# A change to a kernel

A Trainium2 kernel in raw Bass. Each change is traced through the code before it is run; then its result is given, and at the end why.

## The kernel

This version passes the check below. Parts that the changes do not touch are left out, as marked.

~~~python
from contextlib import ExitStack
import concourse.bass as bass
import numpy as np
from concourse import mybir
ALU = mybir.AluOpType
ACT = mybir.ActivationFunctionType
F32 = mybir.dt.float32
F32R = mybir.dt.float32r
AX_X = mybir.AxisListType.X
P = 128
B, NQ, DIM = 2, 64, 256
TOK = B * NQ
NCTX, CTX = 1024, 512
KT = DIM // P
CT = CTX // P
KEYT = NCTX // P
H0, DH0 = 16, 64
INNER = H0 * DH0
PAIRS = H0 // 2
HA = 4
F, E = 1024, 8
FT = F // P
H1, DH1 = 16, 16
DIN, DST, NH, HD = 512, 128, 8, 64
CONV, TAPS = DIN + 2 * DST, 4
CHT = CONV // P
PAD = NQ + TAPS - 1
POOL, SD, RETDIM = 50, 64, 16
QUARTERS = [(hf, k) for hf in range(2) for k in range(KT)]
XM = [(part, hf, k) for hf in range(2) for part in range(2) for k in range(KT)]
XM_BANK = (1, 7, 2, 3, 6, 0, 1, 7)
XM_AT = [[XM.index((part, hf, k)) for hf, k in QUARTERS] for part in range(2)]
GIVEN_MOE = 7
UNIT = 2048
TERMS = ((0, 0), (0, 1), (1, 0))
UNITS = (["wq", "wk0", "wk1", "wv0", "wv1", "wout", "att", "f1b"] + [f"f1e{e}" for e in range(E)]
         + ["f2b"] + [f"f2e{e}" for e in range(E)] + ["xat", "mb1", "mb2", "mb3"]
         + [f"m1e{e}" for e in range(E)] + [f"m2e{e}" for e in range(E)])
SPLIT = [u for u in UNITS if u[:3] in ("f1e", "f2b", "f2e", "m1e", "m2e")]
RELEASE = {u: n + 1 for n, u in enumerate([u for u in UNITS if u not in SPLIT])}
HALF, SLOTS = UNIT // 2, 4
MOE0 = 2 * SPLIT.index("m1e0")
def half_of(u, n):
    return 2 * SPLIT.index(u) + n
def _made_by(maker_of, p):
    maker = maker_of(p)
    return maker, 1 + sum(1 for q in range(p) if maker_of(q) == maker)
def hi_maker(p):
    return "gpsimd" if MOE0 <= p < MOE0 + SLOTS else "scalar"
def lo_maker(p):
    return "gpsimd" if hi_maker(p) == "gpsimd" or (p % 4 == 3 and p > SLOTS) else "vector"
def slot_free(p):
    if p < SLOTS:
        return "units_used", RELEASE["wout" if p < 2 else "att"]
    return half_used(p - SLOTS)
def hi_done(p):
    maker, n = _made_by(hi_maker, p)
    return "hi_by_" + maker, n
def lo_done(p):
    maker, n = _made_by(lo_maker, p)
    return "lo_by_" + maker, n
def half_used(p):
    u = SPLIT[p // 2]
    if u[1] == "2" and p % 2:
        e = -1 if u == "f2b" else int(u[3:])
        return "y_ps", e + 2 if u[0] == "f" else E + 2 + e + 1
    return "w_used", 1 + sum(1 for q in range(p) if not (SPLIT[q // 2][1] == "2" and q % 2))
NR, NA, NB, NC = 4, 5, 3, 4
ROWS_OF = [(jp, kh) for jp in range(2) for kh in range(2)]
SELF_BANK = ((4, 6), (7, 5))
CONST = {}
COLS = {}
VECS = {}
def _lay(table, items):
    at = 0
    for name, n in items:
        table[name] = (at, at + n)
        at += n
    return at
NCONST = _lay(CONST, [("ident", P), ("neghalf", 1), ("ones", P), ("same", P), ("causal", P), ("tie", P), ("neg", P),
                      ("hmask", 8), ("dec", E), ("fold", NQ), ("headof", 2), ("sum4", 2 * 32),
                      ("ownhead", 32)])
NCOLS = _lay(COLS, [("gate_b1", KT), ("conv_w", CHT * TAPS), ("conv_b", CHT), ("nk", 1), ("gw2", KT * E),
                    ("wr", KT * E), ("D", DIN // P), ("gnorm_w", DIN // P)])
NVECS = _lay(VECS, [("ln_scale", DIM), ("ln_bias", DIM), ("ln_g", DIM), ("ln_b", DIM), ("bo", DIM),
# ... lines 86 to 88 left out
NROWS = F + DIM
N_RSQRT, RSQRT_QK, RSQRT_PAIR = 9, 3, 6
ROWT = B * PAIRS
GROUPS = ROWT // 2
CHUNKS, CHUNK = 16, 1024
TURN = PAIRS
SPLIT_BEHIND = {0: (4, 5), 1: (6,), 2: (7,), TURN + 1: (12, 13), TURN + 2: (14, 15)}
SPLIT_IN_OP = (8, 9, 10, 11)
STAGE = (0, 1, 2, 3, 0, 1, 4, 0, 1, 4, 0, 5, 1, 4, 0, 5)
QK_SET = (2, 1, 3, 2, 3, 2, 3, 3)
QK_AFTER = {j: 1 + max(i for i in range(j) if QK_SET[i] == QK_SET[j]) for j in range(3, PAIRS)}
LATE_KEYS = {r: r - 4 for r in range(4, 4 + PAIRS)}
def plan_places():
    last, plan = {}, []
    def put(unit, place, after=None):
        need = []
        before = last.get(place)
        if before in SPLIT:
            need += [lo_done(half_of(before, n)) for n in range(2)]
        count = max(RELEASE.get(before, 0), RELEASE.get(after, 0))
        if count:
            need.append(("units_used", count))
        last[place] = unit
        plan.append((unit, place, need))
# ... lines 113 to 121 left out
        put(unit, place, after="wout" if n < len(cycle) else None)
# ... lines 123 to 127 left out
PLAN = plan_places()
PLACE = {unit: place for unit, place, _ in PLAN}
LANDED = {unit: 16 * sum(1 for _, q, _ in PLAN[:n + 1] if q == place) for n, (unit, place, _) in enumerate(PLAN)}
def bc(ap, axis, n):
    shape = list(ap.shape)
    shape.insert(axis, n)
    return ap.unsqueeze(axis).to_broadcast(shape)
def cut(base, at, *free):
    n = 1
    for f in free:
        n *= f
    ap = base[:, at:at + n]
    if len(free) == 1:
        return ap
    axes = "abcd"[:len(free)]
    return ap.rearrange(f"p ({' '.join(axes)}) -> p {' '.join(axes)}", **dict(zip(axes, free)))
ONCE = {
# ... lines 145 to 158 left out
def perceiver_kernel(nc, x_in, ctx_in, ctxT_in, units_in, const_in, cols_in, vecs_in, rows_in, gate_in, out):
    with ExitStack() as stack:
        def sb(name, *free):
            return stack.enter_context(nc.sbuf_tensor(name, [P, *free], F32))
        names = {}
        def ev(name):
            if name not in names:
                names[name] = stack.enter_context(nc.semaphore(name))
            return names[name]
        ticked = {kind: [] for kind in ONCE}
        def made(name):
            kind = next(k for k, results in ONCE.items() if name in results)
            return ev(kind), ONCE[kind].index(name) + 1
        def tick(name):
            kind = next(k for k, results in ONCE.items() if name in results)
            ticked[kind].append(name)
            assert ticked[kind] == ONCE[kind][:len(ticked[kind])], "ONCE is not in the program's order"
            return ev(kind), 1
        with ExitStack() as pairs:
            def pair(name, *free):
                return [pairs.enter_context(nc.sbuf_tensor(name + half, [P, *free], F32R)) for half in ("_hi", "_lo")]
            CXT = pair("ctx_turned", CT, NCTX)
            CXN = pair("ctx_split", KEYT, CTX)
            QP = pair("q_keys", CT, PAIRS, P)
            PT = pair("probs_turned", KEYT, 2 * P)
        ctxmem = sb("ctxmem", 8 * UNIT)
        KEYS = cut(ctxmem, 0, B, 4, NCTX // 2)
        ctxN = cut(ctxmem, B * KT * NCTX, B, KEYT, DIM)
        arena = sb("arena", NA * UNIT)
        with ExitStack() as pairs:
            acts = pairs.enter_context(nc.sbuf_tensor("acts", [P, 3 * UNIT], F32R))
        scr = sb("scr", 3 * UNIT)
        with ExitStack() as pairs:
            WH, WL23, WL01 = [pairs.enter_context(nc.sbuf_tensor(name, [P, n, HALF], F32R))
# ... lines 193 to 206 left out
        def c_(name):
            return const[:, CONST[name][0]:CONST[name][1]]
        def p_(name):
            return cols[:, COLS[name][0]:COLS[name][1]]
        def v_(name):
            return vecs[:, VECS[name][0]:VECS[name][1]]
        def unit(name):
            n = PLACE[name]
            if n < NR:
                return fixed[:, n * UNIT:(n + 1) * UNIT]
            if n < NR + NA:
                return arena[:, (n - NR) * UNIT:(n - NR + 1) * UNIT]
            n = (n - NR - NA + NC) % (NB + NC)
            return ctxmem[:, n * UNIT:(n + 1) * UNIT]
        ident = c_("ident")
        cw = p_("conv_w").rearrange("p (t k) -> p t k", t=CHT)
        W = [stack.enter_context(nc.psum_tensor(f"W{n}", [P, 1024], F32)) for n in range(4)]
        def bank(n):
            return W[n // 2][:, 512 * (n % 2):512 * (n % 2) + 512]
# ... lines 226 to 238 left out
        gtok = cut(small, 160, E + 1)
# ... lines 240 to 247 left out
        rl, req, mask = (cut(small, 176 + 8 * n, E) for n in range(3))
        rmax, rsel, rneg, rz, gate = (cut(small, 304 + n, 1) for n in range(5))
# ... lines 250 to 257 left out
        QF = cut(work, 0, PAIRS, TOK)
        NVL = cut(vsb, 0, 2, DH0)
        DW = [cut(hn, P * n, 2, NQ) for n in range(2)]
        gatew = cut(pbuf, 4096, KT, DIM)
        QK, QKT, PA = cut(scr, 0, 512), cut(scr, 512, 4, TOK), cut(scr, 1024, HA, TOK)
        SA, PTA, SQ = cut(scr, 1536, HA, NQ), cut(scr, 1792, HA, TOK), cut(scr, 2304, 512)
        XS = [cut(acts, UNIT * n, E, KT, TOK) for n in range(2)]
        UTS = [cut(acts, 2 * UNIT + F * n, FT, TOK) for n in range(2)]
        HNS = [cut(acts, 2 * UNIT + F + DIM * n, DIM) for n in range(2)]
        DM = cut(acts, 2 * UNIT, E * TOK)
        U = cut(work, 0, F)
        HG, HM, GT = cut(pbuf, 0, KT, TOK), cut(pbuf, 256, KT, B * E), cut(pbuf, 304, TOK)
        MASKT = cut(pbuf, 0, TOK)
        def w_slot(part, p):
            n = p % SLOTS
            return WH[:, n, :] if part == 0 else (WL01[:, n, :] if n < 2 else WL23[:, n - 2, :])
        def half_in(p):
            return unit(SPLIT[p // 2])[:, (p % 2) * HALF:(p % 2 + 1) * HALF]
        QZ = cut(scr, 0, 4, B, 2, NQ)
        WDUP = cut(scr, 2048, KT, 2, 4, P)
        PT1 = [cut(scr, 2048 + 1152 * n, 9, TOK) for n in range(2)]
        SELF, K1 = cut(scr, 4352, B, PAIRS, NQ), cut(scr, 5376, 4, TOK)
        PV = cut(ctxmem, (NB + NC) * UNIT, ROWT, P)
# ... lines 281 to 283 left out
        XC, TH = cut(scr, 1600, CHT, TOK), cut(scr, 2368, CHT * TOK)
        ZS, ZT, ZW = cut(scr, 3136, DIN), cut(scr, 3648, DIN), cut(scr, 4160, DIN)
        DTX, Y2, GM = cut(scr, 4672, DIN), cut(scr, 5184, DIN), cut(scr, 5696, TOK)
        DX = cut(scr, 0, DIN)
        EX, MT = cut(pbuf, 0, NH, TOK), cut(pbuf, 1024, NH, TOK)
        YA, YGT, YSQ = cut(pbuf, 2048, DIN), cut(pbuf, 2560, 4, TOK), cut(scr, 3648, DIN)
        PQ, KM, VM = cut(pbuf, 3072, 2, TOK), cut(pbuf, 3328, TOK), cut(pbuf, 3456, DIM)
        SCB, SCT, CMP, CMP2, KEEP, KEEPS = (cut(pbuf, 3712 + P * n, P) for n in range(6))
        LG, PEN, PM, PMT = (cut(work, P * n, P) for n in range(4))
        RET, RETT = cut(work, 512, DIM), cut(work, 768, KT, TOK)
        GTH, G1 = cut(scr, 832, DIM), cut(scr, 1088, DIM)
        uses67 = []
        for g in range(GROUPS):
            uses67 += [("op_sb", CT * g + c) for c in range(CT)] + [("oT_sb", g)]
        def bank67(kind, n):
            return bank(6 + uses67.index((kind, n)) % 2)
        def q_keys(j, b):
            return W[QK_SET[j]][:, :].rearrange("p (h c b q) -> p c h b q", h=2, c=CT, b=B)[:, :, :, b, :]
        def q_raw(j):
            at = PLACE["wq" if j < PAIRS // 2 else "wk0"] * UNIT + (j % (PAIRS // 2)) * CT * P
            return cut(fixed, at, CT, 2, NQ)
        def q_split(part, j):
            return QP[part][:, :, j, :].rearrange("p c (h q) -> p c h q", h=2)
        def chunk_of(n, part):
            k = n % 4
            return CXT[part][:, k, :] if n % 8 < 4 else CXN[part][:, 2 * k:2 * k + 2, :]
        def chunk_in(n):
            return (ev(f"first_chunk{n}"), 16) if n < 4 else (ev(f"chunk{STAGE[n]}"), 16 * STAGE[4:n + 1].count(STAGE[n]))
        def stage_of(n):
            st = stage[STAGE[n]]
            return st if n % 8 < 4 else st.rearrange("p (t c) -> p t c", t=2)
        def chunk_src(n):
            b, k = n // 8, n % 4
            return ctxT_in[b, k * P:(k + 1) * P] if n % 8 < 4 else \
                ctx_in[b, 2 * k * P:2 * (k + 1) * P].rearrange("(t p) c -> p t c", p=P)
        def f32(ap):
            return ap.bitcast(F32)
        block = stack.enter_context(nc.Block())
        @block.sync
        def _(sync):
            sync.dma_start(x[:, :], x_in).then_inc(ev("x_in"), 16)
            first = CONST["ones"][0]
            sync.dma_start(const[:, 0:first], const_in[:, 0:first]).then_inc(ev("const_in"), 16)
            def load(n):
                name, place, waits = PLAN[n]
                for sem, count in waits:
                    sync.wait_ge(ev(sem), count)
                sync.dma_start(unit(name), units_in[UNITS.index(name)]).then_inc(ev(f"place{place}"), 16)
            def load_first(n):
                sync.dma_start(stage_of(n), chunk_src(n)).then_inc(chunk_in(n)[0], 16)
            def load_keys(half, done):
                part = slice(half * HALF, (half + 1) * HALF)
                sync.dma_start(unit("wk0")[:, part], units_in[UNITS.index("wk0")][:, part]).then_inc(ev(done), 16)
            load(0)
            load_first(0)
            load_keys(0, "wk0_first")
            for n in range(1, 4):
                load_first(n)
            load_keys(1, f"place{PLACE['wk0']}")
            load(2)
            sync.dma_start(const[:, first:], const_in[:, first:]).then_inc(ev("const2_in"), 16)
            sync.wait_ge(ev("ctx_lo"), 4)
            for n in range(3, len(PLAN)):
                load(n)
                if PLAN[n][0] == "f2e0":
                    for b in range(B):
                        for jp, kh in ROWS_OF:
                            at = 64 * jp + 32 * kh
                            src = ctxT_in[b, 0:DIM, kh * 512:(kh + 1) * 512].rearrange("(m j p) k -> j p m k", j=2, p=32)
                            sync.dma_start(KEYS[at:at + 32, b], src[jp]).then_inc(ev("ctxT_in"), 16)
                        sync.dma_start(ctxN[:, b], ctx_in[b, :, DIM:].rearrange("(t p) c -> p t c", p=P))\
                            .then_inc(ev("ctxN_in"), 16)
                if PLAN[n][0] == "xat":
                    sync.wait_ge(ev("y_ps"), 1)
                    sync.dma_start(bias_rows[0:E, :], rows_in[E + 1:2 * E + 1, :]).then_inc(ev("rows2_in"), 16)
            sync.wait_ge(ev("y_used"), 2 * (E + 1))
            sync.dma_start(out, x[:, :]).then_inc(ev("stored"), 16)
            sync.wait_ge(ev("stored"), 16)
        @block.gpsimd
        def _(pool):
            def load_chunk(n):
                before = [m for m in range(n) if STAGE[m] == STAGE[n]]
                if before:
                    pool.wait_ge(ev("ctx_lo"), before[-1] + 1)
                if STAGE[n] == 5 and not before:
                    pool.wait_ge(ev("qp_ps"), PAIRS)
                pool.dma_start(stage_of(n), chunk_src(n)).then_inc(chunk_in(n)[0], 16)
            def keep_w(part, p):
                if part == 0:
                    u = SPLIT[p // 2]
                    pool.wait_ge(ev(f"place{PLACE[u]}"), LANDED[u])
                    pool.wait_ge(ev(slot_free(p)[0]), slot_free(p)[1])
                    pool.tensor_copy(w_slot(0, p), half_in(p)).then_inc(ev(hi_done(p)[0]), 1)
                else:
                    pool.wait_ge(ev(hi_done(p)[0]), hi_done(p)[1])
                    pool.tensor_tensor(w_slot(1, p), half_in(p), f32(w_slot(0, p)), ALU.subtract)\
                        .then_inc(ev(lo_done(p)[0]), 1)
            pool.wait_ge(ev("const_in"), 16)
            for n in range(N_RSQRT):
                pool.wait_ge(ev("var_ready"), n + 1)
                src, dst, wide = {RSQRT_QK: (ssq, rqk, 8), RSQRT_PAIR: (ve2, rstd2, 2)}.get(n, (ve, rstd, 1))
                pool.tensor_tensor(dst, src, c_("neghalf").to_broadcast([P, wide]), ALU.pow)\
                    .then_inc(ev("rstd_ready"), 1)
                if n == 0:
                    pool.dma_start(cols[:, :], cols_in).then_inc(ev("cols_in"), 16)
                    for k in range(4, CHUNKS):
                        load_chunk(k)
                        if k == 7:
                            pool.dma_start(vecs[:, :], vecs_in.partition_broadcast(P)).then_inc(ev("vecs_in"), 16)
                            pool.dma_start(bias_rows[0:E + 1, :], rows_in[0:E + 1, :]).then_inc(ev("rows_in"), 16)
                            pool.dma_start(gatew, gate_in).then_inc(ev("gatew_in"), 16)
                if n == 1:
                    pool.memset(PA, 0.0).then_inc(ev("pa_zero"), 1)
                if n == 4:
                    for p in range(SLOTS, MOE0):
                        if lo_maker(p) == "gpsimd":
                            keep_w(1, p)
                if n == 5:
                    for m in range(4):
                        pool.memset(probs1[:, m, NCTX + NQ * (1 - m % 2):NCTX + NQ * (2 - m % 2)], 0.0)\
                            .then_inc(ev("pads_zero"), 1)
                    for p in range(MOE0, MOE0 + SLOTS):
                        keep_w(0, p)
                        keep_w(1, p)
                if n == 6:
                    pool.memset(XP[:, :, :, 0:TAPS - 1], 0.0).then_inc(ev("xp_zero"), 1)
                if n == N_RSQRT - 1:
                    for p in range(MOE0 + SLOTS, 2 * len(SPLIT)):
                        if lo_maker(p) == "gpsimd":
                            keep_w(1, p)
        @block.scalar
        def _(act):
            turned = [0]
            def keep_xT(ps):
                turned[0] += 1
                act.wait_ge(ev("xT_ps"), turned[0])
                act.copy(xT[:, :, :], ps[:, 0:DIM].rearrange("p (k t) -> p k t", k=KT)).then_inc(ev("xT_sb"), 1)
            def keep_w_hi(u, halves=(0, 1)):
                for p in [half_of(u, n) for n in halves]:
                    act.wait_ge(ev(f"place{PLACE[u]}"), LANDED[u])
                    act.wait_ge(ev(slot_free(p)[0]), slot_free(p)[1])
                    act.copy(w_slot(0, p), half_in(p)).then_inc(ev(hi_done(p)[0]), 1)
            def hidden(n, func):
                for hf in range(2):
                    if hf == 0:
                        act.wait_ge(ev("pre_ps"), n + 1)
                    else:
                        last = half_used(half_of(("f1e", "m1e")[n] + str(E - 1), 1))
                        act.wait_ge(ev(last[0]), last[1])
                    act.activation(U[:, hf * 512:(hf + 1) * 512], bank(4 + hf), func).then_inc(ev("u_ready"), 1)
                for hf in range(2):
                    act.wait_ge(ev("uT_ps"), 2 * n + hf + 1)
                    act.copy(UTS[0][:, 4 * hf:4 * hf + 4, :], bank(6 + hf).rearrange("p (t m) -> p t m", t=4))\
                        .then_inc(ev("uh_sb"), 1)
            def keep_hi(n):
                act.wait_ge(*chunk_in(n))
                if n == 8:
                    act.wait_ge(ev("sim_done"), TURN)
                if n == 12:
                    act.wait_ge(ev("op_ps"), CT * GROUPS // 2)
                act.copy(chunk_of(n, 0), stage_of(n)).then_inc(ev("ctx_hi"), 1)
# ... lines 445 to 448 left out
            def keep_q(j):
                act.wait_ge(ev("qp_ps"), j + 1)
                act.copy(q_raw(j), q_keys(j, 1)).then_inc(ev("q_raw"), 1)
                act.copy(q_split(0, j), q_keys(j, 0)).then_inc(ev("qh_sb"), 1)
            def keep_first_q():
                act.wait_ge(ev("qp_ps"), 1)
                act.copy(q_split(0, 0), q_keys(0, 0)).then_inc(ev("qh_sb"), 1)
                for n in range(1, 4):
                    keep_hi(n)
                act.wait_ge(ev("ql_sb"), 1)
                act.copy(q_raw(0), q_keys(0, 1)).then_inc(ev("q_raw"), 1)
            def keep_q_hi(j):
                act.wait_ge(ev("sim_done"), j + 1)
                act.wait_ge(ev("q_raw"), j + 1)
                act.copy(q_split(0, j), q_raw(j)).then_inc(ev("qh_sb"), 1)
            def keep_probs_hi(r):
                for c in range(2):
                    act.wait_ge(ev("pt_ps"), 2 * r + c + 1)
                    act.copy(PT[0][:, 4 * c:4 * c + 4, (r % 2) * P:(r % 2 + 1) * P],
                             bank(4 + c).rearrange("p (t m) -> p t m", t=4)).then_inc(ev("ph_sb"), 1)
            def keep_op(g):
                for c in range(CT):
                    act.wait_ge(ev("op_ps"), CT * g + c + 1)
                    if g >= 2 and c == 0:
                        act.wait_ge(ev("oT_ps"), g - 1)
                    if 2 * g + 3 == TURN - 1:
                        keep_hi(SPLIT_IN_OP[c])
                    act.copy(op[g % 2][:, c], bank67("op_sb", CT * g + c)[:, 0:2 * P].rearrange("p (h q) -> p h q", h=4))\
                        .then_inc(ev("op_sb"), 1)
            def softmax0(r):
                act.wait_ge(ev("negm_ready"), r + 1)
                if r >= 2:
                    act.wait_ge(ev("pt_ps"), 2 * (r - 1))
                act.activation(probs0[:, r % 2, :], W[r % 2][:, :], ACT.Exp, bias=negm[:, r:r + 1],
                               accum_out=stat[:, r, 1:2]).then_inc(ev("exp_done"), 1)
                act.activation(stat[:, r, 0:1], null_s[:, r:r + 1], ACT.Exp, bias=negm[:, r:r + 1])\
                    .then_inc(ev("p0_done"), 1)
                act.wait_ge(ev("rinv_ready"), r + 1)
                act.mul(probs0[:, r % 2, :], probs0[:, r % 2, :], rinv0[:, r:r + 1]).then_inc(ev("probs_ready"), 1)
# ... lines 488 to 544 left out
            for k in range(KT):
                w = unit("xat")[:, k * 768:k * 768 + 512].rearrange("p (j d) -> p j d", d=32)
                ins = act.copy(WDUP[:, k].rearrange("p n m (j u d) -> p (n m j) u d", j=2, u=2), bc(w, 2, 2))
            ins.then_inc(*tick("xat_dup"))
            act.activation(z1[:, 0, 0:1], c_("neghalf"), ACT.Exp)
            keep_xT(bank(4))
# ... lines 551 to 639 left out
        def _(dve):
            steps, asked, given = [0], [0], [0]
            def step(ins):
                steps[0] += 1
                ins.then_inc(ev("vector_step"), 1)
                dve.wait_ge(ev("vector_step"), steps[0])
            def rsqrt(ins, meanwhile=None):
                asked[0] += 1
                ins.then_inc(ev("var_ready"), 1)
                if meanwhile:
                    step(meanwhile())
                dve.wait_ge(ev("rstd_ready"), asked[0])
            def twice_normed(v, eps):
                return dve.tensor_scalar(v, mv[:, 1:2], 1.0 + eps, eps * eps, ALU.mult, ALU.add)
            def moments(src):
                step(dve.bn_stats(st6, src))
                step(dve.bn_aggr(mv, st6))
            def norm(src, dst, eps):
                moments(src)
                rsqrt(dve.tensor_scalar(ve, mv[:, 1:2], eps, None, ALU.add))
                return dve.tensor_scalar(dst, src, mv[:, 0:1], rstd, ALU.subtract, ALU.mult)
            def give(ins):
                given[0] += 1
                ins.then_inc(ev("xn_ready"), 1)
            def keep_w_lo(u, halves=(0, 1)):
                for p in [half_of(u, n) for n in halves]:
                    if lo_maker(p) == "vector":
                        dve.wait_ge(ev(hi_done(p)[0]), hi_done(p)[1])
                        dve.tensor_tensor(w_slot(1, p), half_in(p), f32(w_slot(0, p)), ALU.subtract)\
                            .then_inc(ev(lo_done(p)[0]), 1)
            def use_hidden(n):
                for hf in range(2):
                    dve.wait_ge(ev("uh_sb"), 2 * n + hf + 1)
                    dve.tensor_tensor(UTS[1][:, 4 * hf:4 * hf + 4, :], bank(6 + hf).rearrange("p (t m) -> p t m", t=4),
                                      f32(UTS[0][:, 4 * hf:4 * hf + 4, :]), ALU.subtract).then_inc(ev("ul_sb"), 1)
            dve.memset(hn[:, 0:P], 1.0).then_inc(ev("warm_in"), 1)
            dve.wait_ge(ev("x_in"), 16)
            give(norm(x[:, :], xn[:, :], 1e-5))
            def keep_lo(n):
                dve.wait_ge(ev("ctx_hi"), n + 1)
                dve.tensor_tensor(chunk_of(n, 1), stage_of(n), f32(chunk_of(n, 0)), ALU.subtract)\
                    .then_inc(ev("ctx_lo"), 1)
# ... lines 682 to 685 left out
            def keep_q_lo(b, j):
                dve.wait_ge(ev("qh_sb"), b * PAIRS + j + 1)
                dve.tensor_tensor(q_split(1, j), q_raw(j) if b else q_keys(j, 0), f32(q_split(0, j)), ALU.subtract)\
                    .then_inc(ev("ql_sb"), 1)
            def keep_probs_lo(r):
                for c in range(2):
                    dve.wait_ge(ev("ph_sb"), 2 * r + c + 1)
                    at = (slice(None), slice(4 * c, 4 * c + 4), slice((r % 2) * P, (r % 2 + 1) * P))
                    dve.tensor_tensor(PT[1][at], bank(4 + c).rearrange("p (t m) -> p t m", t=4), f32(PT[0][at]),
                                      ALU.subtract).then_inc(ev("pl_sb"), 1)
            def keep_heads(g):
                dve.wait_ge(ev("oT_ps"), g + 1)
                b, j = g // (GROUPS // B), 2 * (g % (GROUPS // B))
                dve.tensor_copy(oT0[:, j:j + 2, b * NQ:(b + 1) * NQ],
                                bank67("oT_sb", g)[:, 0:P].rearrange("p (j q) -> p j q", j=2)).then_inc(ev("oT_sb"), 1)
# ... lines 701 to 718 left out
            def null_probs(g):
                dve.wait_ge(ev("rinv_ready"), 2 * g + 2)
                step(dve.tensor_tensor(w_null[:, 2 * g:2 * g + 2], stat[:, 2 * g:2 * g + 2, 0], rinv0[:, 2 * g:2 * g + 2],
                                       ALU.mult))
                if g >= 2:
                    dve.wait_ge(ev("oT_ps"), g - 1)
                dve.tensor_tensor(DW[g % 2], bc(c_("fold"), 1, 2), bc(w_null[:, 2 * g:2 * g + 2], 2, NQ), ALU.mult)\
                    .then_inc(ev("dw_ready"), 1)
# ... lines 727 to 790 left out
            for b in range(B):
                lo, hi = b * NQ, (b + 1) * NQ
                ins = dve.tensor_tensor(PA[lo:hi, :, lo:hi], SA[lo:hi], bc(srec[lo:hi], 2, NQ), ALU.mult)
            ins.then_inc(*tick("probsA"))
            keep_w_lo("f1e0")
            dve.wait_ge(*made("outA_ps"))
# ... lines 797 to 810 left out
            dve.wait_ge(ev("gmix_ready"), 1)
            dve.tensor_copy(gtok[0:NQ, 0:E], gmix[0:NQ, 0, :]).then_inc(ev("gtok_ready"), 1)
            dve.tensor_copy(gtok[NQ:P, 0:E], gmix[NQ:P, 1, :]).then_inc(ev("gtok_ready"), 1)
            dve.tensor_copy(gtok[:, E:E + 1], c_("ones")[:, 0:1]).then_inc(ev("gtok_ready"), 1)
            for e in range(E):
                for b in range(B):
# ... lines 817 to 820 left out
                if e >= 2:
                    keep_w_lo(f"f1e{e}")
            keep_w_lo("f2b")
            use_hidden(0)
            for n in range(E + 1):
                if n < E:
                    keep_w_lo(f"f2e{n}")
                dve.wait_ge(ev("y_ps"), n + 1)
                if n == 0:
                    dve.tensor_tensor(x[:, :], bank(0)[:, 0:DIM], x[:, :], ALU.add).then_inc(ev("y_used"), 1)
                else:
                    dve.scalar_tensor_tensor(out=x[:, :], in0=bank(n % 4)[:, 0:DIM], scalar=gtok[:, n - 1:n],
                                             in1=x[:, :], op0=ALU.mult, op1=ALU.add).then_inc(ev("y_used"), 1)
                dve.wait_ge(ev("y_used"), n + 1)
            give(norm(x[:, :], hn[:, :], 1e-5))
            step(dve.tensor_tensor(x[:, :], x[:, :], v_("b_proj"), ALU.add))
            step(dve.tensor_reduce(hmask, c_("hmask").rearrange("p (g h) -> p h g", h=2), AX_X, ALU.add))
            dve.wait_ge(*made("q1_ps"))
            for b in range(B):
                q = bank(5).rearrange("p (m t) -> p m t", m=4)[:, :, b * NQ:(b + 1) * NQ]
                dve.tensor_tensor(QZ[:, :, b], bc(q, 2, 2), bc(bc(hmask, 1, 4), 3, NQ), ALU.mult)\
                    .then_inc(ev("qz_ready"), 1)
            for r in range(ROWT + 4):
                if r >= 7 and r % 4 == 3:
                    dve.wait_ge(ev("pv1_ps"), r - 3)
                    dve.tensor_copy(PV[:, r - 7:r - 3, :], bank(6).rearrange("p (r m) -> p r m", r=4))\
                        .then_inc(ev("pv1_sb"), 1)
                if r < ROWT:
# ... lines 849 to 851 left out
                    if r < B:
                        dve.wait_ge(ev("self_ps"), r + 1)
                        own = SELF[:, r].rearrange("p (m j) q -> p m j q", j=2)
                        for jp in range(2):
                            ins = dve.tensor_copy(own[:, :, jp, :],
                                                  bank(SELF_BANK[r][jp])[:, 0:4 * NQ].rearrange("p (m q) -> p m q", m=4))
                        ins.then_inc(ev("self_sb"), 1)
                        dve.wait_ge(ev("self_sb"), r + 1)
                        step(dve.tensor_reduce(selfmax[:, r * PAIRS:(r + 1) * PAIRS], SELF[:, r], AX_X, ALU.max))
# ... lines 861 to 899 left out
            for k in range(TAPS - 1):
# ... lines 901 to 908 left out
                if k == TAPS - 3:
# ... lines 910 to 912 left out
                    dve.tensor_scalar(dtA, dtAn, -1.0, None, ALU.mult).then_inc(*tick("dtA_ready"))
            ins.then_inc(*tick("conv_done"))
            dve.wait_ge(*made("conv_tanh"))
            dve.scalar_tensor_tensor(out=XC.rearrange("p t m -> p (t m)"), in0=TH, scalar=1.0,
# ... lines 917 to 986 left out
            step(dve.tensor_reduce(rsel, req, AX_X, ALU.max))
            dve.tensor_scalar(mask, req, rsel, None, ALU.is_equal).then_inc(*tick("mask_ready"))
            dve.wait_ge(*made("mask_ready"))
            for hf in range(2):
                dve.tensor_tensor(DM.rearrange("p (e t) -> p e t", e=E)[:, 4 * hf:4 * hf + 4], bc(ident, 1, 4),
                                  bc(mask[:, 4 * hf:4 * hf + 4], 2, TOK), ALU.mult).then_inc(ev("dm_ready"), 1)
            dve.tensor_scalar(rneg, rmax, -1.0, None, ALU.mult).then_inc(*tick("rneg"))
            for n, (hf, k) in enumerate(QUARTERS):
# ... lines 995 to 997 left out
            dve.wait_ge(*made("rz"))
            step(dve.reciprocal(gate, rz))
            step(dve.tensor_scalar(mask, mask, gate, None, ALU.mult))
            for e in range(2, E):
                keep_w_lo(f"m1e{e}")
            keep_w_lo("m2e0")
            use_hidden(1)
            for n in range(E + 1):
                m = E + 1 + n
                if 1 <= n < E:
                    keep_w_lo(f"m2e{n}")
                dve.wait_ge(ev("y_ps"), m + 1)
                if n == 0:
                    ins = dve.scalar_tensor_tensor(out=x[:, :], in0=bank(0)[:, 0:DIM], scalar=gate, in1=x[:, :],
                                                   op0=ALU.mult, op1=ALU.add)
                else:
                    ins = dve.scalar_tensor_tensor(out=x[:, :], in0=bank(n % 4)[:, 0:DIM], scalar=mask[:, n - 1:n],
                                                   in1=x[:, :], op0=ALU.mult, op1=ALU.add)
                ins.then_inc(ev("y_used"), 1)
                dve.wait_ge(ev("y_used"), m + 1)
        @block.tensor
        def _(pe):
            turned, taken = [0], [0]
            def need(u):
                pe.wait_ge(ev(f"place{PLACE[u]}"), LANDED[u])
            def stay_warm(n, times):
                for _ in range(times):
                    pe.matmul(bank(n)[:, 0:P], ident, ident, start=True, stop=True)
            def kept_turned(mm):
                turned[0] += 1
                mm.then_inc(ev("xT_ps"), 1)
                pe.wait_ge(ev("xT_sb"), turned[0])
            def turn_x(dst, src, let_go=False):
                taken[0] += 1
                pe.wait_ge(ev("xn_ready"), taken[0])
                mm = pe.transpose(dst[:, 0:P], src[:, 0:P], ident)
                if let_go:
                    mm.then_inc(ev("units_used"), 1)
                kept_turned(pe.transpose(dst[:, P:2 * P], src[:, P:2 * P], ident))
# ... lines 1037 to 1088 left out
            def turn_probs(r):
                pe.wait_ge(ev("probs_ready"), r + 1)
                for c in range(2):
                    if r == 0:
                        pe.wait_ge(ev("ql_sb"), 6)
                        pe.wait_ge(ev("q_raw"), 6)
                    if r >= 1:
                        pe.wait_ge(ev("pl_sb"), 2 * r - 1 + c)
                    for t in range(4):
                        mm = pe.transpose(bank(4 + c)[:, t * P:(t + 1) * P],
                                          probs0[:, r % 2, (4 * c + t) * P:(4 * c + t + 1) * P], ident)
                    mm.then_inc(ev("pt_ps"), 1)
            def free67(kind, n):
                at = uses67.index((kind, n))
                if at >= 2:
                    before, m = uses67[at - 2]
                    pe.wait_ge(ev(before), m + 1)
                return bank67(kind, n)
            def attend(g):
                pe.wait_ge(ev("pl_sb"), 4 * (g + 1))
                if g % (GROUPS // B) == 0:
                    pe.wait_ge(ev("ctx_lo"), 8 if g == 0 else CHUNKS)
                if g == 0:
                    pe.wait_ge(ev("ql_sb"), PAIRS)
# ... lines 1113 to 1173 left out
            def project_out(pairs):
                for j in pairs:
                    mm = pe.matmul(bank(0)[:, 0:DIM], oT0[:, j, :], wo[:, j, :], start=(j == 0), stop=(j == PAIRS - 1))
                    if j == PAIRS - 2:
                        mm.then_inc(ev("units_used"), 1)
                return mm
# ... lines 1180 to 1228 left out
            mm.then_inc(*tick("gh_ps"))
            def split_products(u, products):
                for p in (half_of(u, 0), half_of(u, 1)):
                    pe.wait_ge(ev(lo_done(p)[0]), lo_done(p)[1])
                    mm = products(p)
                    if half_used(p)[0] == "w_used":
                        mm.then_inc(ev("w_used"), 1)
                return mm
            def layer1(u, e, biases=None):
                if e == E - 1:
                    for hf in range(2):
                        pe.matmul(bank(4 + hf), biases, bias_rows[0:biases.shape[0], 512 * hf:512 * (hf + 1)],
                                  start=False, stop=False)
                def products(p):
                    k = p % 2
                    for hf in range(2):
                        for n, (a, z) in enumerate(TERMS):
                            last = k == 1 and n == 2 and e == E - 1
                            mm = pe.matmul(bank(4 + hf), XS[a][:, e, k, :], w_slot(z, p)[:, hf * 512:(hf + 1) * 512],
                                           start=u == "m1e0" and k == 0 and n == 0, stop=last)
                            if last and hf == 0:
                                mm.then_inc(ev("pre_ps"), 1)
                    return mm
# ... lines 1252 to 1262 left out
            for e in range(E):
# ... lines 1264 to 1268 left out
                if e == 0:
                    pe.wait_ge(ev("gtok_ready"), 3)
                    pe.transpose(bank(3)[0:E + 1, 0:P], gtok, ident).then_inc(ev("gT_ps"), 1)
            def turn_hidden(n):
                for hf in range(2):
                    pe.wait_ge(ev("u_ready"), 2 * n + hf + 1)
                    for t in range(4):
                        mm = pe.transpose(bank(6 + hf)[:, t * P:(t + 1) * P],
                                          U[:, (4 * hf + t) * P:(4 * hf + t + 1) * P], ident)
                    mm.then_inc(ev("uT_ps"), 1)
            def layer2(u, n):
                if n % (E + 1) >= 4:
                    pe.wait_ge(ev("y_used"), n - 3)
                def products(p):
                    if u in ("f2b", "m2e0"):
                        pe.wait_ge(ev("ul_sb"), 2 * (n // (E + 1)) + p % 2 + 1)
                    for t in range(4 * (p % 2), 4 * (p % 2) + 4):
                        for i, (a, z) in enumerate(TERMS):
                            mm = pe.matmul(bank(n % (E + 1) % 4)[:, 0:DIM], UTS[a][:, t, :],
                                           w_slot(z, p)[:, (t % 4) * DIM:(t % 4 + 1) * DIM], start=(t == 0 and i == 0),
                                           stop=(t == FT - 1 and i == 2 and u != "f2b"))
                    return mm
                return split_products(u, products)
            turn_hidden(0)
            layer2("f2b", 0)
            pe.matmul(bank(0)[:, 0:DIM], GT[0:E + 1, :], bias_rows[0:E + 1, F:], start=False, stop=True)\
                .then_inc(ev("y_ps"), 1)
            for e in range(E):
                layer2(f"f2e{e}", e + 1).then_inc(ev("y_ps"), 1)
            stay_warm(5, 11)
            turn_x(bank(4), hn)
            need("xat")
            pe.wait_ge(*made("xat_dup"))
            wx = unit("xat")[:, 0:KT * 768].rearrange("p (k n) -> p k n", k=KT)
            wp = unit("xat")[:, KT * 768:].rearrange("p (k n) -> p k n", k=KT)
            for n, bk in enumerate((5, 7)):
                for m in range(4):
                    for k in range(KT):
# ... lines 1307 to 1312 left out
            def sim1(r):
                b, j = r % 2, r // 2
                if r < 2:
                    pe.wait_ge(ev("qz_ready"), r + 1)
                if r >= 2:
                    pe.wait_ge(ev("exp1_done"), r - 1)
                for kh in range(2):
                    at = 64 * (j % 2) + 32 * kh
                    mm = pe.matmul(W[r % 2][:, kh * 512:(kh + 1) * 512],
                                   QZ[at:at + 32, j // 2, b].rearrange("p h q -> p (h q)"),
                                   KEYS[at:at + 32, b, j // 2, :], start=True, stop=True)
                mm.then_inc(ev("sim1_done"), 1)
# ... lines 1325 to 1338 left out
            def turn1(r):
                pe.wait_ge(ev("exp1_done"), r + 1)
                for c in range(3):
                    if r >= 1:
                        pe.wait_ge(ev(("pt1_sbA", "pt1_sbV")[c % 2]), (2 * r if c != 1 else r))
                    elif c == 0:
                        pe.wait_ge(ev("self_sb"), 2)
                    for t in range(3):
                        mm = pe.transpose(bank((4, 5, 7)[c])[:, t * P:(t + 1) * P],
                                          probs1[:, r % 4, (3 * c + t) * P:(3 * c + t + 1) * P], ident)
                    mm.then_inc(ev("pt1_ps"), 1)
            def attend1(r):
                b, j = r % 2, r // 2
                pe.wait_ge(ev("pt1_sbA"), 2 * (r + 1))
                pe.wait_ge(ev("pt1_sbV"), r + 1)
                if r >= 4 and r % 4 == 0:
                    pe.wait_ge(ev("pv1_sb"), r // 4)
                for t in range(9):
                    v = ctxN[:, b, t, 32 * j:32 * j + 32] if t < 8 else vsb[:, 32 * j:32 * j + 32]
                    at = 32 * (t % 4)
                    mm = pe.matmul(bank(6)[at:at + 32, (r % 4) * P:(r % 4 + 1) * P], v, PT1[r % 2][:, t, :],
                                   start=(t < 4), stop=(t > 4))
                mm.then_inc(ev("pv1_ps"), 1)
# ... lines 1362 to 1494 left out
            pe.wait_ge(*made("mask_ready"))
            pe.transpose(bank(0)[0:E, 0:P], mask, ident).then_inc(*tick("maskT_ps"))
            pe.wait_ge(*made("hn_lo"))
            for n, (part, hf, k) in enumerate(XM):
# ... lines 1499 to 1509 left out
                if e == E - 1:
                    pe.wait_ge(ev("rows2_in"), 16)
                layer1(f"m1e{e}", e, MASKT[0:E, :])
            turn_hidden(1)
            pe.matmul(bank(0)[:, 0:DIM], MASKT[0:E, :], bias_rows[0:E, F:], start=True, stop=True)\
                .then_inc(ev("y_ps"), 1)
            for e in range(E):
                layer2(f"m2e{e}", E + 2 + e).then_inc(ev("y_ps"), 1)
def _unit(*parts):
    flat = []
    for a, rows in parts:
        tiles = a.shape[0] // rows
        a = a.reshape(tiles, rows, a.shape[1]).transpose(1, 0, 2).reshape(rows, -1)
        flat.append(a if rows == P else np.concatenate([a, np.zeros((P - rows, a.shape[1]), a.dtype)]))
    a = np.concatenate(flat, axis=1)
    return np.concatenate([a, np.zeros((P, UNIT - a.shape[1]), a.dtype)], axis=1)
def _columns(a):
    return a.reshape(a.shape[0] // P, P, -1).transpose(1, 0, 2).reshape(P, -1)
def _lay_units(i):
# ... lines 1529 to 1531 left out
    u = {"wq": [(i["L0_xattn_Wq"], P)], "wk0": [(wk[:512], P)], "wk1": [(wk[512:], P)],
         "wv0": [(wv[:256], P)], "wv1": [(wv[256:], P)], "wout": [(i["L0_xattn_Wout"], P)],
         "att": [(att, P), (i["L0_attn_Wo"].T, P)],
         "f1b": [(i["L0_ffn_W1"].T, P)], "f2b": [(i["L0_ffn_W2"].T, P)],
         "xat": [(i["L1_xattn_w_qkv"].T, P), (i["L1_xattn_w_proj"].T, P)],
         "mb1": [(inw[:, DIN:DIN + CONV], P), (inw[:, DIN + CONV:], P)],
         "mb2": [(inw[:, :DIN], P), (i["L1_attn_out_w"].T, P)],
         "mb3": [(i["L1_attn_scorer_w1"].T, P), (i["L1_attn_summ_w"].T, P), (i["L1_attn_q_w"].T, P),
                 (i["L1_attn_k_w"].T, SD), (i["L1_attn_v_w"].T, SD), (i["L1_attn_gate_w"].T, P)]}
    for e in range(E):
        u[f"f1e{e}"] = [(i["L0_ffn_TW1"][e].T, P)]
        u[f"f2e{e}"] = [(i["L0_ffn_TW2"][e].T, P)]
        u[f"m1e{e}"] = [(i["L1_ffn_W1"][e], P)]
        u[f"m2e{e}"] = [(i["L1_ffn_W2"][e], P)]
    return np.stack([_unit(*u[name]) for name in UNITS])
def _lay_constants():
    t = np.arange(P)
    same = (t[:, None] // NQ == t[None, :] // NQ)
    causal = same & (t[:, None] <= t[None, :])
    c = {"ident": np.eye(P), "ones": np.ones((P, P)), "same": same, "causal": causal,
         "tie": same & (t[:, None] < t[None, :]), "neg": np.where(causal, 0.0, -1e30),
         "hmask": np.where(t[:, None] // DH1 == np.arange(8)[None, :], DH1 ** -0.5, 0.0),
         "neghalf": np.full((P, 1), -0.5), "dec": np.tile(np.arange(E, 0, -1), (P, 1)),
         "fold": t[:, None] % NQ == np.arange(NQ)[None, :], "headof": t[:, None] // DH0 == np.arange(2)[None, :],
         "sum4": np.concatenate([(t[:, None] % 32 == np.arange(32)) & (np.arange(32) // DH1 == hh) for hh in range(2)], 1),
         "ownhead": t[:, None] // NQ == np.arange(32)[None, :] // DH1}
    return np.concatenate([np.asarray(c[name], np.float32) for name in CONST], axis=1)
def kernel(**inputs):
# ... lines 1560 to 1589 left out
    args = [nc.dram_tensor(name, a.shape, mybir.dt.from_np(a.dtype), kind="ExternalInput").ap()
            for name, a in arrays.items()]
    result = nc.dram_tensor("result_dram", (TOK, DIM), F32, kind="ExternalOutput").ap()
# ... lines 1593 to 1596 left out
~~~

## The check

Each version is built for the chip and then run in the instruction-level simulator with its race detector on. The run must end, and the outputs must be finite and agree with the reference within bounds. A version can fail by a data race, a semaphore race, a deadlock, NaN or inf, wrong values, a read of memory that it has not written, or a refusal by the build. The simulator fills memory that was never written with NaN and refuses most reads of bytes that still belong to an earlier tile. The race detector takes semaphore waits and drains, with what follows from them, as order. Queue order serves between TensorE's matmuls and transposes, except in the row-tile case below; on another engine it does not order a compute instruction's write after an earlier compute instruction's read, whatever the distance. It also counts as data races, when nothing orders them, two engines on one PSUM bank and 32-partition quadrant, reads included; two matmuls from different row tiles of one tiling mode into one bank and quadrant; and two Pool instructions in which different Q7 cores both read or both write the same 16 partitions, the cores being counted from each operand's start partition. A wait on an engine's compute instruction covers its earlier compute instructions. Most reads of SBUF or PSUM bytes last written under another tensor's name are refused, padding included.

## Change 1, to the kernel above

~~~diff
--- before.py
+++ after.py
@@ -39,6 +39,8 @@
 SPLIT = [u for u in UNITS if u[:3] in ("f1e", "f2b", "f2e", "m1e", "m2e")]
 RELEASE = {u: n + 1 for n, u in enumerate([u for u in UNITS if u not in SPLIT])}
 HALF, SLOTS = UNIT // 2, 4
+PAIRED = E - 2
+YOUT = 1 + PAIRED // 2 + E - PAIRED
 MOE0 = 2 * SPLIT.index("m1e0")
 def half_of(u, n):
     return 2 * SPLIT.index(u) + n
@@ -60,11 +62,22 @@
     maker, n = _made_by(lo_maker, p)
     return "lo_by_" + maker, n
 def half_used(p):
+    done = y_done(p)
+    if done:
+        return "y_ps", done
+    return "w_used", 1 + sum(1 for q in range(p) if not y_done(q))
+def y_done(p):
     u = SPLIT[p // 2]
-    if u[1] == "2" and p % 2:
-        e = -1 if u == "f2b" else int(u[3:])
-        return "y_ps", e + 2 if u[0] == "f" else E + 2 + e + 1
-    return "w_used", 1 + sum(1 for q in range(p) if not (SPLIT[q // 2][1] == "2" and q % 2))
+    if u[1] != "2" or p % 2 == 0:
+        return 0
+    before = 0 if u[0] == "f" else YOUT
+    if u == "f2b":
+        return before + 1
+    e = int(u[3:])
+    if e >= PAIRED:
+        return before + 1 + PAIRED // 2 + e - PAIRED + 1
+    return before + 1 + (e + 1) // 2 if e % 2 else 0
+USE_AFTER = {3: (0, 1), 5: (2, 3), 7: (4, 5), E: (6, 7)}
 NR, NA, NB, NC = 4, 5, 3, 4
 ROWS_OF = [(jp, kh) for jp in range(2) for kh in range(2)]
 SELF_BANK = ((4, 6), (7, 5))
@@ -271,6 +284,10 @@
         def w_slot(part, p):
             n = p % SLOTS
             return WH[:, n, :] if part == 0 else (WL01[:, n, :] if n < 2 else WL23[:, n - 2, :])
+        def y_of(e):
+            if e >= PAIRED:
+                return bank(e - PAIRED)[:, 0:DIM]
+            return bank(e // 2 + 1)[:, e % 2 * DIM:(e % 2 + 1) * DIM]
         def half_in(p):
             return unit(SPLIT[p // 2])[:, (p % 2) * HALF:(p % 2 + 1) * HALF]
         QZ = cut(scr, 0, 4, B, 2, NQ)
@@ -667,6 +684,11 @@
                         dve.wait_ge(ev(hi_done(p)[0]), hi_done(p)[1])
                         dve.tensor_tensor(w_slot(1, p), half_in(p), f32(w_slot(0, p)), ALU.subtract)\
                             .then_inc(ev(lo_done(p)[0]), 1)
+            def use_y(n, e, weights):
+                dve.wait_ge(ev("y_ps"), n * YOUT + 2 + (e // 2 if e < PAIRED else PAIRED // 2 + e - PAIRED))
+                dve.scalar_tensor_tensor(out=x[:, :], in0=y_of(e), scalar=weights[:, e:e + 1],
+                                         in1=x[:, :], op0=ALU.mult, op1=ALU.add).then_inc(ev("y_used"), 1)
+                dve.wait_ge(ev("y_used"), n * (E + 1) + e + 2)
             def use_hidden(n):
                 for hf in range(2):
                     dve.wait_ge(ev("uh_sb"), 2 * n + hf + 1)
@@ -825,13 +847,12 @@
             for n in range(E + 1):
                 if n < E:
                     keep_w_lo(f"f2e{n}")
-                dve.wait_ge(ev("y_ps"), n + 1)
                 if n == 0:
+                    dve.wait_ge(ev("y_ps"), 1)
                     dve.tensor_tensor(x[:, :], bank(0)[:, 0:DIM], x[:, :], ALU.add).then_inc(ev("y_used"), 1)
-                else:
-                    dve.scalar_tensor_tensor(out=x[:, :], in0=bank(n % 4)[:, 0:DIM], scalar=gtok[:, n - 1:n],
-                                             in1=x[:, :], op0=ALU.mult, op1=ALU.add).then_inc(ev("y_used"), 1)
-                dve.wait_ge(ev("y_used"), n + 1)
+                    dve.wait_ge(ev("y_used"), 1)
+                for e in USE_AFTER.get(n, ()):
+                    use_y(0, e, gtok)
             give(norm(x[:, :], hn[:, :], 1e-5))
             step(dve.tensor_tensor(x[:, :], x[:, :], v_("b_proj"), ALU.add))
             step(dve.tensor_reduce(hmask, c_("hmask").rearrange("p (g h) -> p h g", h=2), AX_X, ALU.add))
@@ -1003,18 +1024,15 @@
             keep_w_lo("m2e0")
             use_hidden(1)
             for n in range(E + 1):
-                m = E + 1 + n
                 if 1 <= n < E:
                     keep_w_lo(f"m2e{n}")
-                dve.wait_ge(ev("y_ps"), m + 1)
                 if n == 0:
-                    ins = dve.scalar_tensor_tensor(out=x[:, :], in0=bank(0)[:, 0:DIM], scalar=gate, in1=x[:, :],
-                                                   op0=ALU.mult, op1=ALU.add)
-                else:
-                    ins = dve.scalar_tensor_tensor(out=x[:, :], in0=bank(n % 4)[:, 0:DIM], scalar=mask[:, n - 1:n],
-                                                   in1=x[:, :], op0=ALU.mult, op1=ALU.add)
-                ins.then_inc(ev("y_used"), 1)
-                dve.wait_ge(ev("y_used"), m + 1)
+                    dve.wait_ge(ev("y_ps"), YOUT + 1)
+                    dve.scalar_tensor_tensor(out=x[:, :], in0=bank(0)[:, 0:DIM], scalar=gate, in1=x[:, :],
+                                             op0=ALU.mult, op1=ALU.add).then_inc(ev("y_used"), 1)
+                    dve.wait_ge(ev("y_used"), E + 2)
+                for e in USE_AFTER.get(n, ()):
+                    use_y(1, e, mask)
         @block.tensor
         def _(pe):
             turned, taken = [0], [0]
@@ -1276,25 +1294,45 @@
                         mm = pe.transpose(bank(6 + hf)[:, t * P:(t + 1) * P],
                                           U[:, (4 * hf + t) * P:(4 * hf + t + 1) * P], ident)
                     mm.then_inc(ev("uT_ps"), 1)
-            def layer2(u, n):
-                if n % (E + 1) >= 4:
-                    pe.wait_ge(ev("y_used"), n - 3)
+            def hidden_ready(u, p):
+                if u == "f2b":
+                    pe.wait_ge(ev("ul_sb"), p % 2 + 1)
+                if u in ("m2e0", "m2e1") and p % 2 == 0:
+                    pe.wait_ge(ev("ul_sb"), 3 + int(u[3:]))
+            def layer2(u, out):
                 def products(p):
-                    if u in ("f2b", "m2e0"):
-                        pe.wait_ge(ev("ul_sb"), 2 * (n // (E + 1)) + p % 2 + 1)
+                    hidden_ready(u, p)
                     for t in range(4 * (p % 2), 4 * (p % 2) + 4):
-                        for i, (a, z) in enumerate(TERMS):
-                            mm = pe.matmul(bank(n % (E + 1) % 4)[:, 0:DIM], UTS[a][:, t, :],
-                                           w_slot(z, p)[:, (t % 4) * DIM:(t % 4 + 1) * DIM], start=(t == 0 and i == 0),
-                                           stop=(t == FT - 1 and i == 2 and u != "f2b"))
+                        for n, (a, z) in enumerate(TERMS):
+                            mm = pe.matmul(out, UTS[a][:, t, :], w_slot(z, p)[:, (t % 4) * DIM:(t % 4 + 1) * DIM],
+                                           start=(t == 0 and n == 0), stop=(t == FT - 1 and n == 2 and u != "f2b"))
                     return mm
                 return split_products(u, products)
+            def layer2_pair(n, e):
+                for half in range(2):
+                    u = f"{'fm'[n]}2e{e + half}"
+                    def products(p):
+                        hidden_ready(u, p)
+                        for tt in range(2):
+                            t = 4 * half + 2 * (p % 2) + tt
+                            for m, (a, z) in enumerate(TERMS):
+                                mm = pe.matmul(bank(e // 2 + 1), UTS[a][:, t, :],
+                                               w_slot(z, p)[:, tt * 2 * DIM:(tt + 1) * 2 * DIM],
+                                               start=(t == 0 and m == 0), stop=(t == FT - 1 and m == 2))
+                        return mm
+                    mm = split_products(u, products)
+                mm.then_inc(ev("y_ps"), 1)
+            def layer2_experts(n):
+                for e in range(0, PAIRED, 2):
+                    layer2_pair(n, e)
+                for e in range(PAIRED, E):
+                    pe.wait_ge(ev("y_used"), n * (E + 1) + (1 if e == PAIRED else 3))
+                    layer2(f"{'fm'[n]}2e{e}", y_of(e)).then_inc(ev("y_ps"), 1)
             turn_hidden(0)
-            layer2("f2b", 0)
+            layer2("f2b", bank(0)[:, 0:DIM])
             pe.matmul(bank(0)[:, 0:DIM], GT[0:E + 1, :], bias_rows[0:E + 1, F:], start=False, stop=True)\
                 .then_inc(ev("y_ps"), 1)
-            for e in range(E):
-                layer2(f"f2e{e}", e + 1).then_inc(ev("y_ps"), 1)
+            layer2_experts(0)
             stay_warm(5, 11)
             turn_x(bank(4), hn)
             need("xat")
@@ -1513,8 +1551,7 @@
             turn_hidden(1)
             pe.matmul(bank(0)[:, 0:DIM], MASKT[0:E, :], bias_rows[0:E, F:], start=True, stop=True)\
                 .then_inc(ev("y_ps"), 1)
-            for e in range(E):
-                layer2(f"m2e{e}", E + 2 + e).then_inc(ev("y_ps"), 1)
+            layer2_experts(1)
 def _unit(*parts):
     flat = []
     for a, rows in parts:
@@ -1540,9 +1577,14 @@
                  (i["L1_attn_k_w"].T, SD), (i["L1_attn_v_w"].T, SD), (i["L1_attn_gate_w"].T, P)]}
     for e in range(E):
         u[f"f1e{e}"] = [(i["L0_ffn_TW1"][e].T, P)]
-        u[f"f2e{e}"] = [(i["L0_ffn_TW2"][e].T, P)]
         u[f"m1e{e}"] = [(i["L1_ffn_W1"][e], P)]
-        u[f"m2e{e}"] = [(i["L1_ffn_W2"][e], P)]
+    second = {"f": i["L0_ffn_TW2"].transpose(0, 2, 1), "m": i["L1_ffn_W2"]}
+    for kind, w in second.items():
+        for e in range(PAIRED, E):
+            u[f"{kind}2e{e}"] = [(w[e], P)]
+        for e in range(0, PAIRED, 2):
+            both = np.concatenate([w[e], w[e + 1]], axis=1)
+            u[f"{kind}2e{e}"], u[f"{kind}2e{e + 1}"] = [(both[:F // 2], P)], [(both[F // 2:], P)]
     return np.stack([_unit(*u[name]) for name in UNITS])
 def _lay_constants():
     t = np.arange(P)
~~~

### Trace

1. The hunks in order.
- Constants: `PAIRED` = 6, `YOUT` = 1+3+2 = 6.
- `half_used` now goes through `y_done`. `USE_AFTER` maps loop trip to experts.
- `y_of(e)`: banks 1 to 3, in two 256-column halves, for experts 0-5. Bank 0 for e6 and bank 1 for e7, columns 0:256.
- VectorE `use_y`: waits `y_ps`, increments and waits `y_used`.
- Two VectorE loops (layer 0 with `gtok`, layer 1 with `mask`) now use the outputs in batches.
- TensorE: `hidden_ready`, `layer2` with an `out` operand, `layer2_pair` with 512-column outputs, `layer2_experts`. Both call sites change.
- Host: `_lay_units` lays two experts' second weights side by side and splits them by rows of F.

2. `y_ps` values. Layer 0: f2b's bias matmul gives 1, pairs (0,1), (2,3), (4,5) give 2, 3, 4, e6 gives 5, e7 gives 6. Layer 1: MASKT matmul 7, pairs 8, 9, 10, e6 11, e7 12. `use_y` waits `n * YOUT + 2 + (e // 2 ...)`: e=0,1 at 2, e=4,5 at 4, e=6 at 2+3 = 5, e=7 at 6; layer 1 adds 6. `y_done`: f2b odd half 1; f2e1 `1 + (2)//2` = 2; f2e5 4; f2e6 1+3+0+1 = 5; f2e7 6; m2e1 6+1+1 = 8; m2e7 12. All agree. The sync queue's `wait_ge(ev("y_ps"), 1)` still means that the GT bias matmul has finished with `bias_rows`.

3. `w_used`. Does the TensorE increment follow the new rule? `split_products` increments where `half_used(p)[0] == "w_used"`. In a pair, the even expert's two halves and the odd expert's first half each give one; the odd expert's second half gives none, and `mm.then_inc(ev("y_ps"), 1)` stands on its last matmul. Halves are consumed in rising p, so the count `1 + sum(...)` is the issue position. `hidden` asks for f1e7's second half, p=15, which is `w_used` 16, as before. One engine raises each of these semaphores, in program order; the Trainium skill's TensorE page states that matmuls complete in program order, so a wait on value k names one instruction.

4. `y_used`. Layer 0: first use 1, then expert e leaves e+2, so e7 leaves 9. Layer 1: 10, then 9+e+2, ending at 18. The final sync wait is `2 * (E + 1)` = 18. Each use is followed by a wait on its own count, which closes the read-after-write on `x` on VectorE.

5. PSUM hazards. Can e6 write bank 0 while VectorE still reads the base output? `pe.wait_ge(ev("y_used"), n * (E + 1) + 1)` is met only after that read: 1 or 10. Can e7 write bank 1 while pair (0,1) is being read? Its wait is 3 or 12, the value e1's read leaves. Pairs have no `y_used` wait, but are the first expert outputs of the layer to write banks 1, 2 and 3, and VectorE then reads another bank: bank 0 while 1 is written, 1 while 2 is written, 2 while 3, and 3 while 0 or 1.

6. What of earlier readers of banks 1 to 3? The old loop wrote those banks at n=1, 2, 3 with no wait either, in the same sequence position or earlier: f2e2 wrote bank 3 third, and now the third pair does so after twice as many experts. The collision rule is per bank and quadrant, so widening from 256 to 512 columns adds no bank. After layer 0, `stay_warm(5, 11)` writes bank 5 and `turn_x` waits for `xn_ready`, which VectorE raises after e7's read.

7. Accumulation bits. `start=(t == 0 and m == 0)` with `t = 4 * half + 2 * (p % 2) + tt`: half 0 gives t = 0,1 then 2,3; half 1 gives 4,5 then 6,7. One start per pair, covering all 512 columns, and stop at t=7. No other group opens in that bank meanwhile. The 512 fp32 columns are exactly one 2 KiB bank, legal for one matmul, as layer 1 uses too.

8. Weight layout. `both` is [1024, 512]. Even expert's unit: rows 0-511, four tiles of 128 rows, each 512 columns, total 2048 = `UNIT`. Half p holds tiles 2(p%2) and 2(p%2)+1, and the slice `tt * 2 * DIM:(tt + 1) * 2 * DIM` is tile tt. The odd unit holds rows 512-1023, matching t = 4..7. Columns 0:256 belong to e and 256:512 to e+1, which `y_of` reads. `transpose(0, 2, 1)` equals the old per-expert `.T`. Experts 6 and 7 keep the old layout and `layer2`'s old slice. The hidden activations are shared by all experts, so pairing columns keeps the product.

9. Hidden readiness. f2b waits `ul_sb` 1, then 2; the layer-0 experts come after it. In layer 1, m2e0 needs only t = 0..3, written by `use_hidden(1)` hf=0: `3 + 0` = 3. m2e1 needs t = 4..7: 4. The odd half of m2e0 uses t = 2,3, still below 4, so the missing wait on p odd loses nothing.

10. Deadlock, layer 0. VectorE n=0 makes f2e0's lo, then waits `y_ps` 1. At n=1, f2e1 (p=20,21) needs slots of f2b: `w_used` and `y_ps` 1. At n=2, f2e2 (p=22) needs f2e0's first half, which TensorE reaches with the lo that VectorE made at n=0. At n=3, f2e3's second half (p=25) needs p=21, `y_ps` 2, obtainable from f2e0 and f2e1; then experts 0 and 1 are used. At n=5, f2e5 needs `y_ps` 3; use 2,3. At n=7, f2e7 needs `y_ps` 4 and its lo is made before any wait for e6 or e7; TensorE's waits of 1 and 3 are already met. n=8 uses 6,7. No cycle.

11. Layer 1 and the other makers. m2e1's slots come from m1e7; m2e2's second half (p=55) needs p=51, now `w_used`, reachable once `ul_sb` 3 arrives; m2e3 needs `y_ps` 8. GpSimd's m1e0 and m1e1 halves wait on p=30..33: `w_used`, `y_ps` 5, `w_used`, `y_ps` 6, all reached in layer 0. ScalarE's exact order is partly left out; each of its slot waits is computed by `slot_free`, so it follows the new counts. Lo copies wait on `hi_done`, which follows slot release.

12. Operands. `use_y` has one PSUM input (`y_of(e)`), a [P,1] SBUF scalar and `x`; the output is SBUF. `gtok` has 9 columns and `mask` 8, and e is at most 7. Every `y_of` region is fully written by its matmuls before the matching `y_ps`. No new SBUF tensor appears.

13. Weighing. No fault was found. The riskiest new access is e7's matmuls into bank 1 while VectorE may still read pair (0,1); `pe.wait_ge(ev("y_used"), n * (E + 1) + (1 if e == PAIRED else 3))` closes it. The remaining doubt is a left-out line that waits on an old `y_ps` count, which the printed lines do not show. The forecast is a pass.

Verdict before the run: it passes the check (chance of passing: 92 in 100).

### Result

The version passed the check.

## Why change 1 passed

A near version failed with a data race:

~~~text
PsumBankConflict: PSUM bank conflict (core 0): DVE READ(W0) and the earlier PE WRITE(W0) both use PSUM bank 0, partitions 0-31, and nothing orders them: the earlier instruction is PE instruction #1876 and engine DVE is only synchronized with PE instructions through #1870.
Prior Instruction I-4120 :  PE Matmult out=[dt.float32@W0_set+256:[[1024, 128], [1, 256]]] in=[dt.float32r@w_hi_set+1792:[[4096, 128], [1, 256]], dt.float32r@acts_set+6016:[[6144, 128], [1, 128]]] start_tensor_calc=False stop_tensor_calc=True tile_size=(128, 128) tile_position=(0, 0)  update:S[y_ps]++1
[cut]
~~~

From that version to this one (the hunks that bear on the fault; 6 others are left out):

~~~diff
--- before.py
+++ after.py
@@ -283,6 +285,8 @@
             n = p % SLOTS
             return WH[:, n, :] if part == 0 else (WL01[:, n, :] if n < 2 else WL23[:, n - 2, :])
-        def y_of(i, which):
-            return bank((i + 1) % 4)[:, which * DIM:(which + 1) * DIM]
+        def y_of(e):
+            if e >= PAIRED:
+                return bank(e - PAIRED)[:, 0:DIM]
+            return bank(e // 2 + 1)[:, e % 2 * DIM:(e % 2 + 1) * DIM]
         def half_in(p):
             return unit(SPLIT[p // 2])[:, (p % 2) * HALF:(p % 2 + 1) * HALF]
@@ -681,10 +685,9 @@
                         dve.tensor_tensor(w_slot(1, p), half_in(p), f32(w_slot(0, p)), ALU.subtract)\
                             .then_inc(ev(lo_done(p)[0]), 1)
-            def use_pair(n, i, weights):
-                for e in (2 * i, 2 * i + 1):
-                    dve.wait_ge(ev("y_ps"), n * YOUT + 2 + i + (1 if e == E - 1 else 0))
-                    dve.scalar_tensor_tensor(out=x[:, :], in0=y_of(i, e % 2), scalar=weights[:, e:e + 1],
-                                             in1=x[:, :], op0=ALU.mult, op1=ALU.add).then_inc(ev("y_used"), 1)
-                    dve.wait_ge(ev("y_used"), n * (E + 1) + e + 2)
+            def use_y(n, e, weights):
+                dve.wait_ge(ev("y_ps"), n * YOUT + 2 + (e // 2 if e < PAIRED else PAIRED // 2 + e - PAIRED))
+                dve.scalar_tensor_tensor(out=x[:, :], in0=y_of(e), scalar=weights[:, e:e + 1],
+                                         in1=x[:, :], op0=ALU.mult, op1=ALU.add).then_inc(ev("y_used"), 1)
+                dve.wait_ge(ev("y_used"), n * (E + 1) + e + 2)
             def use_hidden(n):
                 for hf in range(2):
@@ -1292,48 +1295,43 @@
                                           U[:, (4 * hf + t) * P:(4 * hf + t + 1) * P], ident)
                     mm.then_inc(ev("uT_ps"), 1)
-            def layer2_base():
+            def hidden_ready(u, p):
+                if u == "f2b":
+                    pe.wait_ge(ev("ul_sb"), p % 2 + 1)
+                if u in ("m2e0", "m2e1") and p % 2 == 0:
+                    pe.wait_ge(ev("ul_sb"), 3 + int(u[3:]))
+            def layer2(u, out):
                 def products(p):
-                    pe.wait_ge(ev("ul_sb"), p % 2 + 1)
+                    hidden_ready(u, p)
                     for t in range(4 * (p % 2), 4 * (p % 2) + 4):
                         for n, (a, z) in enumerate(TERMS):
-                            mm = pe.matmul(bank(0)[:, 0:DIM], UTS[a][:, t, :], w_slot(z, p)[:, (t % 4) * DIM:(t % 4 + 1) * DIM],
-                                           start=(t == 0 and n == 0), stop=False)
+                            mm = pe.matmul(out, UTS[a][:, t, :], w_slot(z, p)[:, (t % 4) * DIM:(t % 4 + 1) * DIM],
+                                           start=(t == 0 and n == 0), stop=(t == FT - 1 and n == 2 and u != "f2b"))
                     return mm
-                split_products("f2b", products)
-            def layer2_pair(n, i):
-                if i == E // 2 - 1:
-                    pe.wait_ge(ev("y_used"), n * (E + 1) + 1)
-                for u in (f"{'fm'[n]}2e{2 * i}", f"{'fm'[n]}2e{2 * i + 1}"):
+                return split_products(u, products)
+            def layer2_pair(n, e):
+                for half in range(2):
+                    u = f"{'fm'[n]}2e{e + half}"
                     def products(p):
-                        first = 4 * (int(u[3:]) % 2) + 2 * (p % 2)
-                        if u == "m2e0":
-                            pe.wait_ge(ev("ul_sb"), 3)
-                        elif u == "m2e1":
-                            pe.wait_ge(ev("ul_sb"), 4)
-                        if i == E // 2 - 1 and first == FT - 2:
-                            for which in range(2):
-                                for t in (first, first + 1):
-                                    at = (t % 2) * 2 * DIM + which * DIM
-                                    for m, (a, z) in enumerate(TERMS):
-                                        mm = pe.matmul(y_of(i, which), UTS[a][:, t, :], w_slot(z, p)[:, at:at + DIM],
-                                                       start=False, stop=(t == FT - 1 and m == 2), skip_group_check=True)
-                                if which == 0:
-                                    mm.then_inc(ev("y_ps"), 1)
-                            return mm
-                        for t in (first, first + 1):
-                            at = (t % 2) * 2 * DIM
+                        hidden_ready(u, p)
+                        for tt in range(2):
+                            t = 4 * half + 2 * (p % 2) + tt
                             for m, (a, z) in enumerate(TERMS):
-                                mm = pe.matmul(bank((i + 1) % 4), UTS[a][:, t, :], w_slot(z, p)[:, at:at + 2 * DIM],
-                                               start=(t == 0 and m == 0), stop=(t == FT - 1 and m == 2),
-                                               skip_group_check=True)
+                                mm = pe.matmul(bank(e // 2 + 1), UTS[a][:, t, :],
+                                               w_slot(z, p)[:, tt * 2 * DIM:(tt + 1) * 2 * DIM],
+                                               start=(t == 0 and m == 0), stop=(t == FT - 1 and m == 2))
                         return mm
                     mm = split_products(u, products)
                 mm.then_inc(ev("y_ps"), 1)
+            def layer2_experts(n):
+                for e in range(0, PAIRED, 2):
+                    layer2_pair(n, e)
+                for e in range(PAIRED, E):
+                    pe.wait_ge(ev("y_used"), n * (E + 1) + (1 if e == PAIRED else 3))
+                    layer2(f"{'fm'[n]}2e{e}", y_of(e)).then_inc(ev("y_ps"), 1)
             turn_hidden(0)
-            layer2_base()
+            layer2("f2b", bank(0)[:, 0:DIM])
             pe.matmul(bank(0)[:, 0:DIM], GT[0:E + 1, :], bias_rows[0:E + 1, F:], start=False, stop=True)\
                 .then_inc(ev("y_ps"), 1)
-            for i in range(E // 2):
-                layer2_pair(0, i)
+            layer2_experts(0)
             stay_warm(5, 11)
             turn_x(bank(4), hn)
~~~

The place where this could most easily have broken is the last two experts. Expert 6 gets its own `y_ps` increment, so VectorE may start reading it while TensorE is still computing expert 7.

The near version kept both outputs in one bank: `bank((i + 1) % 4)` gives bank 0 at i = 3. It raised `y_ps` after the `which == 0` matmuls, then went on writing columns 256:512 of that bank. The message shows this: DVE reads W0 against a matmul at `W0_set+256` that carries `S[y_ps]++1`. DVE is synchronized through #1870, and the write is #1876. The six from #1871 to #1876 are two t by three terms, the `which == 1` group.

Disjoint columns do not help. The PSUM page of the Trainium skill and the checker both count a conflict by bank and 32-partition quadrant.

Here `return bank(e - PAIRED)[:, 0:DIM]` puts e6 in bank 0 and e7 in bank 1, so e6's early read meets writes to another bank. Bank 1 still held experts 0 and 1; `pe.wait_ge(ev("y_used"), n * (E + 1) + (1 if e == PAIRED else 3))` waits until both are read. Pairs 0 to 2 raise `y_ps` only on the pair's own last matmul into its bank. Behaviour on a chip was not run.

The trace in hindsight. Step 5 decided it. It closes both `y_used` waits (1 or 10, 3 or 12), and its list "bank 0 while 1 is written" covers e6's read beside e7's matmuls, the place where the near version failed. Step 13 ranked e7's reuse of bank 1 as riskiest instead.

Step 10 is loose where it has VectorE make f2e0's lo: VectorE makes only p = 18, and `lo_maker` gives p = 19 to GpSimd, which adds no cycle. Recounts agree: `y_ps` 1 to 6 and 7 to 12, `y_used` 18, p = 15 at `w_used` 16, p = 30 to 33, p = 51 as `w_used`.

Step 6 rests partly on left-out lines, since the readers of banks 1 to 3 before layer 1 are not all printed, and step 11 on ScalarE's unseen order. The pass settles both for the simulator, and with them step 13's doubt about a left-out line on an old `y_ps` count.

To carry over. When a change signals one result earlier so that another engine can read it while TensorE continues, check that the matmuls still to come write a different PSUM bank or quadrant, or wait for that read, because disjoint columns of one bank and quadrant still conflict. Then check that the bank they move to has a wait for its previous reader.
